# A change to a kernel

A Trainium2 kernel in raw Bass. Each change is traced through the code before it is run; then its result is given, and at the end why.

## The inputs

From the reference program:

~~~python
kernel_name = 'mk_dlrm_tower_d1_rec_r8_937e51'
~~~

The reference program's inputs, by name, type and shape:

~~~text
r_dense_features: float32 [512, 128]
ids: int32 [512, 26]
tbl_0: float32 [1250, 128]
tbl_1: float32 [1000, 128]
tbl_2: float32 [1250, 128]
tbl_3: float32 [125000, 128]
tbl_4: float32 [12500, 128]
tbl_5: float32 [1250, 128]
tbl_6: float32 [1000, 128]
tbl_7: float32 [1000, 128]
tbl_8: float32 [12500, 128]
tbl_9: float32 [12500, 128]
tbl_10: float32 [1000, 128]
tbl_11: float32 [1250, 128]
tbl_12: float32 [12500, 128]
tbl_13: float32 [1000, 128]
tbl_14: float32 [12500, 128]
tbl_15: float32 [1000, 128]
tbl_16: float32 [1000, 128]
tbl_17: float32 [1250, 128]
tbl_18: float32 [12500, 128]
tbl_19: float32 [12500, 128]
tbl_20: float32 [1250, 128]
tbl_21: float32 [1000, 128]
tbl_22: float32 [1000, 128]
tbl_23: float32 [12500, 128]
tbl_24: float32 [1000, 128]
tbl_25: float32 [1000, 128]
W_top1: float32 [607, 512]
b_top1: float32 [512]
W_top2: float32 [512, 256]
b_top2: float32 [256]
W_top3: float32 [256, 1]
~~~

## The kernel

This version passes the check below.

~~~python
from contextlib import ExitStack
from itertools import combinations
import numpy as np
import concourse.bass as bass
from concourse import mybir
ALU = mybir.AluOpType
ACT = mybir.ActivationFunctionType
F32 = mybir.dt.float32
F32R = mybir.dt.float32r
I32 = mybir.dt.int32
U32 = mybir.dt.uint32
P = 128
BATCH, DIM, TABLES = 512, 128, 26
TILES = BATCH // P
FEATURES = TABLES + 1
H1, H2 = 512, 256
ROWS = [1250, 1000, 1250, 125000, 12500, 1250, 1000, 1000, 12500, 12500, 1000, 1250, 12500,
        1000, 12500, 1000, 1000, 1250, 12500, 12500, 1250, 1000, 1000, 12500, 1000, 1000]
ONEHOT = [1, 6, 7, 10, 13, 15, 16, 21, 22, 24, 25]
GATHERED = [t for t in range(TABLES) if t not in ONEHOT]
NOH, NG = len(ONEHOT), len(GATHERED)
CHUNKS = 8
PADDED_ROWS = P * CHUNKS
PARTS = 2
SLOT_FEATURE = [1 + t for t in ONEHOT] + [1 + t for t in GATHERED] + [0]
DENSE_SLOT = FEATURES - 1
AGAIN = [DENSE_SLOT] + [DENSE_SLOT - 4 + g for g in range(4)]
SLOTS = FEATURES + len(AGAIN)
VECTORS = 12
SINGLES = FEATURES - 2 * VECTORS
SINGLES_AT = 9
QUADS = P // 4
UNITS = [(0, 8), (8, 8), (16, 8), (24, 8)]
BLOCKS = 3
CLASSES = VECTORS // BLOCKS
SCALAR_MOVES = (2, 3)
GROUP = 4
GROUPS = [list(range(g, min(g + GROUP, NG - GROUP) if g < NG - GROUP else NG)) for g in (NG - GROUP, *range(0, NG - GROUP, GROUP))]
RING = 4
GROUP_BEHIND = {1: 1, 3: 1, 5: 1, 7: 1, 8: 1, 9: 1}
EARLY_GROUPS = sum(GROUP_BEHIND.values())
WARM_UP = 7
HALVES = 2
SPREAD_REGION = {"vector": 0, "scalar": 1}
EARLY_REGION = 1
SCALAR_SPREADS = 2
SCALAR_CHUNKS = 1
FILL = 10
REST = 256
RESTING_TILES = 2
LATE_TILE = TILES - 1
FINE = (LATE_TILE,)
BIAS_BY_TENSOR = (LATE_TILE,)
PARTS_OF_H1 = [[(0, 1), (2, 3)]] * (TILES - 1) + [[(0, 1), (2,), (3,)]]
def halves_of(t):
    return 1 if t in FINE else 2
def cast_pieces(i):
    return HALVES if i == 0 else 1
def cast_number(i, piece):
    return sum(cast_pieces(k) for k in range(i)) + piece
def vector_of(slot):
    return SINGLES_AT + slot if slot < SINGLES else (slot - SINGLES) // 2
def plan_pairs():
    rows_of = [[f] + [FEATURES + n for n, g in enumerate(AGAIN) if g == f] for f in range(FEATURES)]
    pair_at = {}
    def place(pair, seen):
        for a, b in (pair, pair[::-1]):
            for r in rows_of[a]:
                cell = (r, vector_of(b))
                if cell in seen:
                    continue
                seen.add(cell)
                if cell not in pair_at or place(pair_at[cell][0], seen):
                    pair_at[cell] = (pair, b)
                    return True
        return False
    for pair in combinations(range(FEATURES), 2):
        assert place(pair, set())
    return pair_at
PAIR_AT = plan_pairs()
def plan_steps():
    groups = [("group", t, g) for t in range(TILES) for g in range(len(GROUPS))]
    def take(n):
        out = groups[:n]
        del groups[:n]
        return out
    steps = [("bcast", 0), ("bcast", 1), ("fill",), ("cast", 0, 0), ("mark", 0, 0), ("low", 0, 0), ("cast", 0, 1), ("mark", 0, 1), ("low", 0, 1)]
    steps += [("cast", 1, 0), ("mark", 1, 0), ("low", 1, 0), ("mark", 1, 1)]
    for i in range(NOH):
        n = i + 2
        if n < NOH:
            steps.append(("cast", n, 0))
        steps.append(("onehot", i))
        if i % 2 or i == NOH - 1:
            steps.append(("pair", i // 2))
        if i == NOH - 1:
            steps.append(("pair_rest", i // 2))
        if n < NOH:
            steps += [("bcast", n), ("mark", n, 0), ("low", n, 0), ("mark", n, 1)]
        if i == 0:
            steps.append(("dense",))
        steps += take(GROUP_BEHIND.get(i, 0))
    def gram(t, u):
        return [("gram", t, u)]
    def grams(t):
        return [("gram", t, u) for u in range(len(UNITS))]
    def moves(t, parts=range(4)):
        return [("moves", t, j) for j in parts]
    def layer1(t):
        return [step for part in range(len(PARTS_OF_H1[t])) for step in (("head", t, part), ("layer1", t, part))]
    def heads(t):
        return [("head", t, part) for part in range(len(PARTS_OF_H1[t]))]
    def products(t):
        return [("layer1", t, part) for part in range(len(PARTS_OF_H1[t]))]
    steps += gram(0, 0) + take(1) + gram(0, 1) + take(1) + gram(0, 2) + gram(0, 3) + [("sum",)] + moves(0)
    steps += grams(1) + moves(1) + layer1(0) + take(4) + [("layer2", 0)] + grams(2)
    steps += moves(2) + layer1(1) + take(1) + [("layer2", 1)] + take(1) + layer1(2) + [("layer2", 2)] + take(1)
    steps += [("bias", 3)] + heads(3) + take(1)
    steps += [("group_rest", *steps[-1][1:])] + grams(3) + moves(3)
    return steps + products(3) + [("layer2", 3), ("turn",)]
STEPS = plan_steps()
USES = [s for s in STEPS if s[0] in ("onehot", "group", "layer1", "layer2", "turn")]
USE = {s: n for n, s in enumerate(USES)}
LAST_PAIR = ("pair", (NOH - 1) // 2)
LAST_GROUP = ("group", LATE_TILE, len(GROUPS) - 1)
def evicted_by(s):
    if s[0] == "pair_rest":
        return ("vector",)
    if s[0] in ("dense", "pair", "group_rest", "turn"):
        return ("scalar",)
    if s[0] == "group":
        return ("vector",) if s[1] > 1 and s[2] in (0, 2) else ("scalar",)
    if s[0] == "layer1":
        return ("vector",) if s[2] == 1 else ("scalar",)
    return ("vector",) if s[0] == "layer2" else ()
EVICTIONS = {engine: [s for s in STEPS if engine in evicted_by(s)] for engine in ("scalar", "vector")}
def evictions_until(engine, s):
    return EVICTIONS[engine].index(s) + 1
def early_group(s):
    return s[0] == "group" and s[1] * len(GROUPS) + s[2] < EARLY_GROUPS
def late_group(s):
    return s[0] == "group" and s[1] == LATE_TILE and s[2] >= len(GROUPS) - 2
def first_touches():
    touched = [("layer1" if s[0] == "head" else "layer2", *s[1:]) if s[0] in ("head", "bias") else s for s in STEPS]
    return list(dict.fromkeys(s for s in touched if s in USE))
def plan_banks():
    bank_of, ring = {}, 0
    for s in first_touches():
        if early_group(s) or late_group(s):
            bank_of[s] = ("gram", (s[1] * len(GROUPS) + s[2]) % 2)
        else:
            bank_of[s] = ("ring", ring % RING)
            ring += 1
    emptied_by, holder = {}, {}
    for s in first_touches():
        if late_group(s):
            continue
        if bank_of[s] in holder:
            before = holder[bank_of[s]]
            if before[0] == "onehot":
                before = ("pair", before[1] // 2)
            if before in (LAST_PAIR, LAST_GROUP):
                before = (f"{before[0]}_rest", *before[1:])
            emptied_by[s] = before
        holder[bank_of[s]] = s
    return bank_of, emptied_by
BANK_OF, FREED_WITH = plan_banks()
def build(nc, dense_t, dense_qj_t, masks, ids_cols, ids_rows, tables, w_pairs, w_dense_a, w_dense_b, b1, w2, b2, w3, out):
    ctx = ExitStack()
    with ctx:
        def sb(name, shape, dt=F32):
            return ctx.enter_context(nc.sbuf_tensor(name, shape, dt))
        def sem(name):
            return ctx.enter_context(nc.semaphore(name))
        idx = sb("idx", [P, TILES * TABLES], I32)
        ids_in = sb("ids_in", [NOH, BATCH], I32)
        ids_r = sb("ids_r", [NOH, BATCH], F32R)
        pick = sb("pick", [NOH, NOH], F32R)
        row = sb("row", [P, CHUNKS])
        minus_row = sb("minus_row", [P, CHUNKS])
        ident = sb("ident", [P, P])
        warm = sb("warm", [P, 2])
        rest = sb("rest", [P, REST])
        gath = sb("gath", [P, LATE_TILE, NG, DIM])
        xT = sb("xT", [P, TILES, QUADS, 4, SLOTS])
        table = sb("table", [P, 3, CHUNKS * DIM])
        parts = sb("parts", [P, 2, PARTS, CHUNKS * DIM], F32R)
        distance = sb("distance", [P, 2, BATCH])
        ids_bc = sb("ids_bc", [P, 2, BATCH], I32)
        onehot = sb("onehot", [P, 2, CHUNKS, BATCH], F32R)
        overlaid = sb("overlaid", [P, VECTORS + SINGLES], I32)
        stage = sb("stage", [P, 2, 2, VECTORS, QUADS])
        pairs = sb("pairs", [P, 2, BLOCKS, P])
        wp = sb("wp", [P, BLOCKS, H1])
        wd = sb("wd", [P, 3, H1])
        denseT = sb("denseT", [P, BATCH])
        dense_qj = sb("dense_qj", [P, BATCH])
        b1_sb = sb("b1_sb", [P, H1 // P])
        w2_sb = sb("w2_sb", [P, H1 // P, H2])
        b2_bc = sb("b2_bc", [P, H2])
        ones = sb("ones", [1, P])
        w3_bc = sb("w3_bc", [P, H2])
        h1T = sb("h1T", [P, 2, H1 // P, P])
        h2 = sb("h2", [P, H2])
        h2w = sb("h2w", [P, H2])
        y = sb("y", [P, TILES])
        y_rows = sb("y_rows", [TILES, P])
        bank = [ctx.enter_context(nc.psum_tensor(f"bank{i}", [P, 2, 512], F32)) for i in range(RING // 2)]
        gram = [ctx.enter_context(nc.psum_tensor(f"gram{i}", [P, 2, 512], F32)) for i in range(len(UNITS) // 2)]
        idx_loaded = sem("idx_loaded")
        ids_loaded = sem("ids_loaded")
        ids_rounded = sem("ids_rounded")
        pick_ready = sem("pick_ready")
        bcast_full = {"scalar": sem("bcast_full_for_scalar"), "vector": sem("bcast_full_for_vector")}
        ids_bc_loaded = [sem(f"ids_bc_loaded{i}") for i in range(NOH)]
        table_loaded = [sem(f"table_loaded{i}") for i in range(NOH)]
        denseT_loaded = sem("denseT_loaded")
        dense_qj_loaded = sem("dense_qj_loaded")
        warm_zeroed = sem("warm_zeroed")
        wd_loaded = sem("wd_loaded")
        wp_loaded = sem("wp_loaded")
        b1_loaded = sem("b1_loaded")
        w2_loaded = sem("w2_loaded")
        b2_loaded = sem("b2_loaded")
        w3_loaded = sem("w3_loaded")
        rows_in = [[sem(f"rows_in{p}_{g}") for g in range(len(GROUPS))] for p in range(TILES)]
        rested = sem("rested")
        ident_zeroed = sem("ident_zeroed")
        ident_ready = sem("ident_ready")
        row_ready = sem("row_ready")
        minus_row_ready = sem("minus_row_ready")
        odd_overlaid = sem("odd_overlaid")
        wd_summed = sem("wd_summed")
        distance_ready = sem("distance_ready")
        onehots_ready = {"scalar": sem("onehots_by_scalar"), "vector": sem("onehots_by_vector")}
        high_ready = sem("high_ready")
        parts_ready = sem("parts_ready")
        bank_full = sem("bank_full")
        freed = {"scalar": sem("freed_by_scalar"), "vector": sem("freed_by_vector")}
        gram_full = sem("gram_full")
        base_copied = sem("base_copied")
        masks_loaded = sem("masks_loaded")
        staged = sem("staged")
        moved = {"scalar": sem("moved_by_scalar"), "vector": sem("moved_by_vector")}
        ones_ready = sem("ones_ready")
        biased = sem("biased")
        y_turned = sem("y_turned")
        y_stored = sem("y_stored")
        block = ctx.enter_context(nc.Block())
        def gathered(t, s):
            if t < LATE_TILE:
                return gath[:, t, s, :]
            return table[:, s // CHUNKS, s % CHUNKS * DIM:(s % CHUNKS + 1) * DIM]
        def bank_at(s):
            where, n = BANK_OF[s]
            if where == "ring":
                return bank[n // 2][:, n % 2, :]
            return gram[EARLY_REGION][:, n, :]
        @block.sync
        def _(sp):
            sp.dma_start(idx[:], ids_cols).then_inc(idx_loaded, 16)
            def load_table(i):
                if i >= 3:
                    sp.wait_ge(parts_ready, cast_number(i - 2, 0))
                sp.dma_start(table[:, i % 3, :], tables[ONEHOT[i]].rearrange("(p c) d -> p (c d)", c=CHUNKS)
                             ).then_inc(table_loaded[i], 16)
            def spread_ids(i):
                if i >= SCALAR_SPREADS + 2:
                    sp.wait_ge(onehots_ready["scalar"], HALVES * SCALAR_CHUNKS * (i - 1))
                sp.dma_start(ids_bc[:, i % 2, :], ids_rows[i:i + 1, :].broadcast_to([P, BATCH])
                             ).then_inc(ids_bc_loaded[i], 16)
            load_table(0)
            load_table(1)
            spread_ids(2)
            load_table(2)
            sp.dma_start(dense_qj[:], dense_qj_t).then_inc(dense_qj_loaded, 16)
            for i in range(3, NOH):
                load_table(i)
                spread_ids(i)
            sp.dma_start(denseT[:], dense_t).then_inc(denseT_loaded, 16)
            sp.dma_start(wd[:, 0, :], w_dense_a).then_inc(wd_loaded, 16)
            sp.dma_start(wd[:, 1, :], w_dense_b).then_inc(wd_loaded, 16)
            sp.dma_start(overlaid[:], masks).then_inc(masks_loaded, 16)
            sp.dma_start(wp[:], w_pairs).then_inc(wp_loaded, 16)
            sp.dma_start(b1_sb[:], b1).then_inc(b1_loaded, 16)
            sp.dma_start(w2_sb[:], w2).then_inc(w2_loaded, 16)
            sp.dma_start(b2_bc[:], b2.broadcast_to([P, H2])).then_inc(b2_loaded, 16)
            sp.dma_start(w3_bc[:], w3.broadcast_to([P, H2])).then_inc(w3_loaded, 16)
            sp.wait_ge(y_turned, 1)
            sp.dma_start(out.rearrange("(t p) o -> t (p o)", t=TILES), y_rows[:]).then_inc(y_stored, 16)
            sp.wait_ge(y_stored, 16)
        @block.gpsimd
        def _(pool):
            nc.gpsimd.memset(ident[:], 0.0).then_inc(ident_zeroed, 1)
            pool.wait_ge(ident_zeroed, 1)
            nc.gpsimd.affine_select(out=ident[:], in_=ident[:], compare_op=ALU.not_equal, fill=1.0, base=0,
                                    pattern=[[-1, P]], channel_multiplier=1).then_inc(ident_ready, 1)
            nc.gpsimd.iota(row[:], [[1, CHUNKS]], base=0, channel_multiplier=CHUNKS,
                           allow_small_or_imprecise_dtypes=True).then_inc(row_ready, 1)
            nc.gpsimd.iota(minus_row[:], [[-1, CHUNKS]], base=0, channel_multiplier=-CHUNKS,
                           allow_small_or_imprecise_dtypes=True).then_inc(minus_row_ready, 1)
            pool.wait_ge(idx_loaded, 16)
            for t in range(TILES):
                if t == LATE_TILE:
                    pool.wait_ge(parts_ready, cast_number(NOH, 0))
                for g, group in enumerate(GROUPS):
                    for s in group:
                        nc.gpsimd.indirect_dma_start(
                            gathered(t, s), None, tables[GATHERED[s]],
                            bass.IndirectOffsetOnAxis(
                                idx[:, t * TABLES + GATHERED[s]:t * TABLES + GATHERED[s] + 1].bitcast(U32), 0),
                        ).then_inc(rows_in[t][g], 16)
                    if t < RESTING_TILES:
                        nc.gpsimd.memset(rest[:], 0.0).then_inc(rested, 1)
                        pool.wait_ge(rested, len(GROUPS) * t + g + 1)
        def unit_columns(s, slots, vectors):
            _, t, u = s
            first_quad, quads = UNITS[u]
            n = halves_of(t)
            return (stage[:, t % 2, 0:n, vectors, first_quad:first_quad + quads],
                    gram[u // 2][:, u % 2, 0:quads * n * FEATURES].rearrange("p (q j c) -> p j c q", j=n, c=FEATURES
                                                                             )[:, :, slots, :])
        def overlay_mask(columns, halves, quads):
            n = columns.stop - columns.start
            return overlaid[:, columns].unsqueeze(1).unsqueeze(3).broadcast_to([P, halves, n, quads])
        def bcast_bank(i, engine):
            return gram[SPREAD_REGION[engine]][:, i % 2, :]
        def scalar_ids(i):
            return bcast_bank(i, "scalar") if i < SCALAR_SPREADS else ids_bc[:, i % 2, :]
        def half_chunks(half):
            n = CHUNKS // HALVES
            chunks = list(range(half * n, half * n + n))
            return chunks[:n - SCALAR_CHUNKS], chunks[n - SCALAR_CHUNKS:]
        def cast_columns(i, piece):
            n = CHUNKS * DIM // cast_pieces(i)
            return slice(piece * n, piece * n + n)
        def moves(s, classes):
            _, t, j = s
            for k in classes:
                yield (pairs[32 * k:32 * k + 32, t % 2, :, QUADS * j:QUADS * j + QUADS],
                       stage[32 * j:32 * j + 32, t % 2, j % halves_of(t), BLOCKS * k:BLOCKS * k + BLOCKS, :])
        def pair_slots(s, first_tile, tiles):
            first = 2 * s[1]
            both = min(2, NOH - first)
            n = slice(first_tile * P, (first_tile + tiles) * P)
            return (xT[:, first_tile:first_tile + tiles, :, :, first:first + both].rearrange("p t q j s -> p (t q j) s"),
                    bank[s[1] % (RING // 2)][:, 0:both, n].rearrange("p s n -> p n s"))
        def group_slots(s, first_quad, quads):
            _, t, g = s
            n = len(GROUPS[g])
            firsts = [NOH + GROUPS[g][0]]
            if firsts[0] in AGAIN:
                firsts.append(FEATURES + AGAIN.index(firsts[0]))
            for s0 in firsts:
                yield (xT[:, t, first_quad:first_quad + quads, :, s0:s0 + n].rearrange("p q j s -> p (q j) s"),
                       bank_at(s)[:, 0:n * P].rearrange("p (s n) -> p n s", s=n)[:, 4 * first_quad:4 * (first_quad + quads), :])
        def hidden(s):
            _, t, part = s
            for n, c in enumerate(PARTS_OF_H1[t][part]):
                yield h1T[:, t % 2, c, :], bank_at(s)[:, n * P:(n + 1) * P], b1_sb[:, c:c + 1]
        @block.scalar
        def _(act):
            act.dma_start(ids_in[:], ids_rows).then_inc(ids_loaded, 16)
            act.wait_ge(warm_zeroed, 1)
            nc.scalar.activation(warm[:, 1:2], warm[:, 0:1], ACT.Abs)
            act.wait_ge(minus_row_ready, 1)
            for s in STEPS:
                if s in USE and "scalar" in evicted_by(s):
                    act.wait_ge(bank_full, USE[s] + 1)
                if s[0] == "cast":
                    _, i, piece = s
                    act.wait_ge(table_loaded[i], 16)
                    if i >= 2:
                        act.wait_ge(bank_full, USE[("onehot", i - 2)] + 1)
                    c = cast_columns(i, piece)
                    nc.scalar.copy(parts[:, i % 2, 0, c], table[:, i % 3, c]).then_inc(high_ready, 1)
                elif s[0] == "mark":
                    _, i, half = s
                    if half == 0:
                        if i < SCALAR_SPREADS:
                            act.wait_ge(bcast_full["scalar"], i + 1)
                        else:
                            act.wait_ge(ids_bc_loaded[i], 16)
                    for k, c in enumerate(half_chunks(half)[1]):
                        n = (HALVES * i + half) * SCALAR_CHUNKS + k
                        if n >= 2:
                            act.wait_ge(onehots_ready["scalar"], n - 1)
                        nc.scalar.activation(distance[:, n % 2, :], scalar_ids(i), ACT.Abs,
                                             bias=minus_row[:, c:c + 1]).then_inc(distance_ready, 1)
                        act.wait_ge(distance_ready, n + 1)
                        nc.scalar.activation(onehot[:, i % 2, c, :], distance[:, n % 2, :], ACT.Relu, bias=1.0,
                                             scale=-1.0).then_inc(onehots_ready["scalar"], 1)
                elif s[0] == "gram":
                    n = len(UNITS) * s[1] + s[2]
                    act.wait_ge(gram_full, n + 1)
                    t, u = s[1:]
                    if t >= 2 and u == 0:
                        act.wait_ge(moved["vector"], t - 1)
                    dst, src = unit_columns(s, slice(SINGLES, FEATURES, 2), slice(0, VECTORS))
                    nc.scalar.copy(dst, src).then_inc(base_copied, 1)
                elif s[0] == "moves":
                    _, t, j = s
                    if j == 0:
                        if t >= 2:
                            act.wait_ge(bank_full, USE[("layer1", t - 2, 1)] + 1)
                        act.wait_ge(staged, len(UNITS) * (t + 1))
                    for dst, src in moves(s, SCALAR_MOVES):
                        last = nc.scalar.copy(dst, src)
                    if j == 3:
                        last.then_inc(moved["scalar"], 1)
                elif s[0] == "layer1" and "scalar" in evicted_by(s):
                    if s == ("layer1", 0, 0):
                        act.wait_ge(b1_loaded, 16)
                    if s[1] >= 2:
                        act.wait_ge(bank_full, USE[("layer2", s[1] - 2)] + 1)
                    for dst, src, bias in hidden(s):
                        last = nc.scalar.activation(dst, src, ACT.Relu, bias=bias)
                    last.then_inc(freed["scalar"], 1)
                elif s[0] == "turn":
                    nc.scalar.copy(y_rows[:], bank_at(s)[0:TILES, 0:P]).then_inc(y_turned, 1)
                elif s[0] == "dense":
                    act.wait_ge(dense_qj_loaded, 16)
                    nc.scalar.copy(xT[:, :, :, :, DENSE_SLOT:DENSE_SLOT + 2].rearrange("p t q j s -> p (t q j) s"),
                                   dense_qj[:].unsqueeze(2).broadcast_to([P, BATCH, 2])).then_inc(freed["scalar"], 1)
                elif s[0] == "pair":
                    act.wait_ge(bank_full, USE[("onehot", min(2 * s[1] + 1, NOH - 1))] + 1)
                    dst, src = pair_slots(s, 0, TILES // 2 if s == LAST_PAIR else TILES)
                    nc.scalar.copy(dst, src).then_inc(freed["scalar"], 1)
                elif s[0] == "group" and "scalar" in evicted_by(s):
                    for dst, src in group_slots(s, 0, QUADS // 2 if s == LAST_GROUP else QUADS):
                        last = nc.scalar.copy(dst, src)
                    last.then_inc(freed["scalar"], 1)
                elif s[0] == "group_rest":
                    for dst, src in group_slots(LAST_GROUP, QUADS // 2, QUADS // 2):
                        last = nc.scalar.copy(dst, src)
                    last.then_inc(freed["scalar"], 1)
        @block.vector
        def _(dve):
            nc.vector.memset(warm[:], 0.0).then_inc(warm_zeroed, 1)
            nc.vector.memset(ones[:], 1.0).then_inc(ones_ready, 1)
            dve.wait_ge(ident_ready, 1)
            nc.vector.tensor_copy(pick[:], ident[0:NOH, 0:NOH]).then_inc(pick_ready, 1)
            dve.wait_ge(ids_loaded, 16)
            nc.vector.tensor_copy(ids_r[:], ids_in[:]).then_inc(ids_rounded, 1)
            dve.wait_ge(row_ready, 1)
            for s in STEPS:
                if s in USE and "vector" in evicted_by(s):
                    dve.wait_ge(bank_full, USE[s] + 1)
                if s[0] == "low":
                    _, i, piece = s
                    dve.wait_ge(high_ready, cast_number(i, piece) + 1)
                    c = cast_columns(i, piece)
                    nc.vector.tensor_tensor(parts[:, i % 2, 1, c], table[:, i % 3, c],
                                            parts[:, i % 2, 0, c].bitcast(F32), ALU.subtract).then_inc(parts_ready, 1)
                elif s[0] == "mark":
                    _, i, half = s
                    if half == 0:
                        dve.wait_ge(bcast_full["vector"], i + 1)
                    chunks = half_chunks(half)[0]
                    c = slice(chunks[0], chunks[-1] + 1)
                    nc.vector.tensor_tensor(
                        onehot[:, i % 2, c, :],
                        bcast_bank(i, "vector").unsqueeze(1).broadcast_to([P, len(chunks), BATCH]),
                        row[:, c].unsqueeze(2).broadcast_to([P, len(chunks), BATCH]), ALU.is_equal
                    ).then_inc(onehots_ready["vector"], 1)
                elif s[0] == "gram":
                    n = len(UNITS) * s[1] + s[2]
                    if n == 0:
                        dve.wait_ge(masks_loaded, 16)
                    t, u = s[1:]
                    dve.wait_ge(base_copied, n + 1)
                    quads = UNITS[u][1]
                    dst, src = unit_columns(s, slice(SINGLES + 1, FEATURES, 2), slice(0, VECTORS))
                    nc.vector.copy_predicated(dst, overlay_mask(slice(0, VECTORS), halves_of(t), quads), src).then_inc(odd_overlaid, 1)
                    dve.wait_ge(odd_overlaid, n + 1)
                    dst, src = unit_columns(s, slice(0, SINGLES), slice(SINGLES_AT, SINGLES_AT + SINGLES))
                    nc.vector.copy_predicated(dst, overlay_mask(slice(VECTORS, VECTORS + SINGLES), halves_of(t), quads), src
                                              ).then_inc(staged, 1)
                elif s[0] == "moves":
                    _, t, j = s
                    if j == 0:
                        if t >= 2:
                            dve.wait_ge(bank_full, USE[("layer1", t - 2, 1)] + 1)
                        dve.wait_ge(staged, len(UNITS) * (t + 1))
                    for dst, src in moves(s, [k for k in range(CLASSES) if k not in SCALAR_MOVES]):
                        last = nc.vector.tensor_copy(dst, src)
                    if j == 3:
                        last.then_inc(moved["vector"], 1)
                elif s[0] == "layer1" and "vector" in evicted_by(s):
                    if s == ("layer1", 0, 1):
                        dve.wait_ge(b1_loaded, 16)
                    if s[1] >= 2:
                        dve.wait_ge(bank_full, USE[("layer2", s[1] - 2)] + 1)
                    for dst, src, bias in hidden(s):
                        last = nc.vector.tensor_scalar(dst, src, bias, 0.0, ALU.add, ALU.max)
                    last.then_inc(freed["vector"], 1)
                elif s[0] == "layer2":
                    t = s[1]
                    if t == 0:
                        dve.wait_ge(w3_loaded, 16)
                    else:
                        dve.wait_ge(freed["vector"], evictions_until("vector", ("layer2", t - 1)))
                    before_relu = bank_at(s)[:, 0:H2]
                    if t not in BIAS_BY_TENSOR:
                        if t == 0:
                            dve.wait_ge(b2_loaded, 16)
                        before_relu = h2[:]
                        nc.vector.tensor_tensor(h2[:], bank_at(s)[:, 0:H2], b2_bc[:], ALU.add).then_inc(biased, 1)
                        dve.wait_ge(biased, t + 1)
                    nc.vector.scalar_tensor_tensor(out=h2w[:], in0=before_relu, scalar=0.0, in1=w3_bc[:],
                                                   op0=ALU.max, op1=ALU.mult, accum_out=y[:, t:t + 1]
                                                   ).then_inc(freed["vector"], 1)
                elif s[0] == "pair_rest":
                    dve.wait_ge(freed["scalar"], evictions_until("scalar", LAST_PAIR))
                    dst, src = pair_slots(LAST_PAIR, TILES // 2, TILES // 2)
                    nc.vector.tensor_copy(dst, src).then_inc(freed["vector"], 1)
                elif s[0] == "group" and "vector" in evicted_by(s):
                    for dst, src in group_slots(s, 0, QUADS):
                        last = nc.vector.tensor_copy(dst, src)
                    last.then_inc(freed["vector"], 1)
                elif s[0] == "sum":
                    dve.wait_ge(wd_loaded, 32)
                    nc.vector.tensor_tensor(wd[:, 2, :], wd[:, 0, :], wd[:, 1, :], ALU.add).then_inc(wd_summed, 1)
        @block.tensor
        def _(pe):
            def wait_evicted(engine, s):
                pe.wait_ge(freed[engine], evictions_until(engine, s))
            def wait_slots(t, u):
                groups = [("group", t, g) for g in range(len(GROUPS))]
                for engine, evictions in EVICTIONS.items():
                    last = [s for s in evictions if s[0] in ("dense", "pair") or s in groups or
                            (s[0] == "pair_rest" and t >= TILES // 2) or
                            (s[0] == "group_rest" and t == LATE_TILE and UNITS[u][0] >= QUADS // 2)]
                    if last:
                        wait_evicted(engine, last[-1])
            pe.wait_ge(ident_ready, 1)
            for _ in range(WARM_UP):
                nc.tensor.transpose(bank[0][:, 0, 0:P], ident[:], ident[:])
            for s in STEPS:
                if s in USE:
                    dst = bank_at(s)
                    if s in FREED_WITH and s[0] != "layer1" and s != ("layer2", LATE_TILE):
                        for engine in evicted_by(FREED_WITH[s]):
                            wait_evicted(engine, FREED_WITH[s])
                if s[0] == "bcast":
                    i = s[1]
                    if i == 0:
                        pe.wait_ge(pick_ready, 1)
                        pe.wait_ge(ids_rounded, 1)
                    for engine in ("vector", "scalar") if i < SCALAR_SPREADS else ("vector",):
                        nc.tensor.matmul(bcast_bank(i, engine), pick[:, i:i + 1].broadcast_to([NOH, P]),
                                         ids_r[:], start=True, stop=True).then_inc(bcast_full[engine], 1)
                if s[0] == "fill":
                    for _ in range(FILL):
                        nc.tensor.transpose(bank[0][:, 0, 0:P], ident[:], ident[:])
                if s[0] == "onehot":
                    i = s[1]
                    for c in range(CHUNKS):
                        if c % (CHUNKS // HALVES) == 0:
                            half = HALVES * i + c // (CHUNKS // HALVES)
                            pe.wait_ge(onehots_ready["scalar"], SCALAR_CHUNKS * (half + 1))
                            pe.wait_ge(onehots_ready["vector"], half + 1)
                            piece = c // (CHUNKS // HALVES)
                            if piece < cast_pieces(i):
                                pe.wait_ge(parts_ready, cast_number(i, piece) + 1)
                        for part in range(PARTS):
                            last = nc.tensor.matmul(dst, parts[:, i % 2, part, c * DIM:(c + 1) * DIM],
                                                    onehot[:, i % 2, c, :],
                                                    start=(c == 0 and part == 0),
                                                    stop=(c == CHUNKS - 1 and part == PARTS - 1))
                    last.then_inc(bank_full, 1)
                elif s[0] == "group":
                    _, t, g = s
                    if late_group(s):
                        pe.wait_ge(staged, len(UNITS) * t)
                    pe.wait_ge(rows_in[t][g], 16 * len(GROUPS[g]))
                    for n, slot in enumerate(GROUPS[g]):
                        last = nc.tensor.transpose(dst[:, n * P:(n + 1) * P], gathered(t, slot), ident[:])
                    last.then_inc(bank_full, 1)
                elif s[0] == "gram":
                    _, t, u = s
                    n = len(UNITS) * t + u
                    wait_slots(t, u)
                    first_quad, quads = UNITS[u]
                    if t == 0 and u // 2 == EARLY_REGION:
                        wait_evicted("scalar", [s for s in EVICTIONS["scalar"] if early_group(s)][-1])
                    if t >= 1:
                        pe.wait_ge(staged, n - len(UNITS) + 1)
                    n = halves_of(t)
                    for q in range(quads):
                        for j in range(0, 4, n):
                            items = xT[:, t, first_quad + q, j:j + n, :]
                            last = nc.tensor.matmul(
                                gram[u // 2][32 * j:32 * (j + n), u % 2, q * n * FEATURES:(q + 1) * n * FEATURES],
                                items, items[:, :, 0:FEATURES], start=True, stop=True)
                    last.then_inc(gram_full, 1)
                elif s[0] == "bias":
                    pe.wait_ge(b2_loaded, 16)
                    pe.wait_ge(ones_ready, 1)
                    for engine in evicted_by(FREED_WITH[("layer2", s[1])]):
                        wait_evicted(engine, FREED_WITH[("layer2", s[1])])
                    nc.tensor.matmul(bank_at(("layer2", s[1]))[:, 0:H2], ones[:], b2_bc[0:1, :], start=True, stop=False)
                elif s[0] == "head":
                    _, t, part = s
                    if (t, part) == (0, 0):
                        pe.wait_ge(wd_summed, 1)
                        pe.wait_ge(denseT_loaded, 16)
                    dst = bank_at(("layer1", t, part))
                    for engine in evicted_by(FREED_WITH[("layer1", t, part)]):
                        wait_evicted(engine, FREED_WITH[("layer1", t, part)])
                    for n, c in enumerate(PARTS_OF_H1[t][part]):
                        nc.tensor.matmul(dst[:, n * P:(n + 1) * P], wd[:, 2, c * P:(c + 1) * P],
                                         denseT[:, t * P:(t + 1) * P], start=(n == 0), stop=False,
                                         skip_group_check=True)
                elif s[0] == "layer1":
                    _, t, part = s
                    if t == 0:
                        pe.wait_ge(wp_loaded, 16)
                    for engine in moved:
                        pe.wait_ge(moved[engine], t + 1)
                    for n, c in enumerate(PARTS_OF_H1[t][part]):
                        for r in range(BLOCKS):
                            last = nc.tensor.matmul(dst[:, n * P:(n + 1) * P], wp[:, r, c * P:(c + 1) * P],
                                                    pairs[:, t % 2, r, :], start=False,
                                                    stop=(r == BLOCKS - 1), skip_group_check=True)
                    last.then_inc(bank_full, 1)
                elif s[0] == "layer2":
                    t = s[1]
                    if t == 0:
                        pe.wait_ge(w2_loaded, 16)
                    for part, blocks in enumerate(PARTS_OF_H1[t]):
                        wait_evicted(evicted_by(("layer1", t, part))[0], ("layer1", t, part))
                        for c in blocks:
                            last = nc.tensor.matmul(dst[:, 0:H2], h1T[:, t % 2, c, :], w2_sb[:, c, :],
                                                    start=(c == 0 and t not in BIAS_BY_TENSOR),
                                                    stop=(c == H1 // P - 1))
                    last.then_inc(bank_full, 1)
                elif s[0] == "turn":
                    wait_evicted("vector", ("layer2", TILES - 1))
                    nc.tensor.matmul(dst[0:TILES, 0:P], y[:], ident[:], start=True, stop=True).then_inc(bank_full, 1)
def pair_rows():
    first = np.cumsum([0] + [FEATURES - 1 - f for f in range(FEATURES - 1)])
    rows = np.full((P, BLOCKS), -1)
    for (r, m), (pair, _) in PAIR_AT.items():
        lo, hi = sorted(SLOT_FEATURE[slot] for slot in pair)
        rows[32 * (m // BLOCKS) + r, m % BLOCKS] = DIM + first[lo] + hi - lo - 1
    assert sorted(rows[rows >= 0]) == list(range(DIM, DIM + FEATURES * (FEATURES - 1) // 2))
    return rows
def overlay_masks():
    slots = list(range(SINGLES + 1, FEATURES, 2)) + list(range(SINGLES))
    masks = np.zeros((SLOTS, len(slots)), np.int32)
    for (r, m), (_, column) in PAIR_AT.items():
        if column in slots:
            masks[r, slots.index(column)] = 1
    return np.tile(masks, (4, 1))
def kernel(**inputs):
    import concourse.bacc as bacc
    from concourse.bass_utils import run_bass_kernel_spmd
    w1 = np.asarray(inputs["W_top1"])
    ids = np.asarray(inputs["ids"])
    rows = pair_rows()
    w_pairs = np.zeros((P, BLOCKS, H1), w1.dtype)
    w_pairs[rows >= 0] = w1[rows[rows >= 0]]
    arrays = {
        "dense_t": np.asarray(inputs["r_dense_features"]).T,
        "dense_qj": np.asarray(inputs["r_dense_features"]).reshape(TILES, 4, QUADS, DIM).transpose(3, 0, 2, 1
                                                                                              ).reshape(DIM, BATCH),
        "masks": overlay_masks(),
        "ids_cols": ids.reshape(TILES, 4, QUADS, TABLES).transpose(2, 1, 0, 3).reshape(P, TILES * TABLES),
        "ids_rows": ids.T[ONEHOT].reshape(NOH, TILES, 4, QUADS).transpose(0, 1, 3, 2).reshape(NOH, BATCH),
        **{f"tbl_{t}": np.asarray(inputs[f"tbl_{t}"]) for t in GATHERED},
        **{f"tbl_{t}": np.pad(np.asarray(inputs[f"tbl_{t}"]), ((0, PADDED_ROWS - ROWS[t]), (0, 0))) for t in ONEHOT},
        "w_pairs": w_pairs,
        "w_dense_a": w1[:DIM],
        "w_dense_b": w1[-DIM:],
        "b1": np.asarray(inputs["b_top1"]).reshape(H1 // P, P).T,
        "w2": np.asarray(inputs["W_top2"]).reshape(H1 // P, P, H2).transpose(1, 0, 2),
        "b2": np.asarray(inputs["b_top2"]).reshape(1, H2),
        "w3": np.asarray(inputs["W_top3"]).reshape(1, H2),
    }
    arrays = {f"in_{k}": np.ascontiguousarray(v) for k, v in arrays.items()}
    nc = bacc.Bacc("TRN2", target_bir_lowering=False, num_devices=1)
    aps = {k[3:]: nc.dram_tensor(k, v.shape, mybir.dt.from_np(v.dtype), kind="ExternalInput").ap()
           for k, v in arrays.items()}
    out = nc.dram_tensor("out", (BATCH, 1), F32, kind="ExternalOutput").ap()
    build(nc, aps["dense_t"], aps["dense_qj"], aps["masks"], aps["ids_cols"], aps["ids_rows"], [aps[f"tbl_{t}"] for t in range(TABLES)],
          aps["w_pairs"], aps["w_dense_a"], aps["w_dense_b"], aps["b1"], aps["w2"], aps["b2"], aps["w3"], out)
    return run_bass_kernel_spmd(nc, [arrays], core_ids=[0]).results[0]["out"]
~~~

## The check

Each version is built for the chip and then run in the instruction-level simulator with its race detector on. The run must end, and the outputs must be finite and agree with the reference within bounds. A version can fail by a data race, a semaphore race, a deadlock, NaN or inf, wrong values, a read of memory that it has not written, or a refusal by the build. The simulator fills memory that was never written with NaN and refuses most reads of bytes that still belong to an earlier tile. The race detector takes semaphore waits and drains, with what follows from them, as order. Queue order serves between TensorE's matmuls and transposes, except in the row-tile case below; on another engine it does not order a compute instruction's write after an earlier compute instruction's read, whatever the distance. It also counts as data races, when nothing orders them, two engines on one PSUM bank and 32-partition quadrant, reads included; two matmuls from different row tiles of one tiling mode into one bank and quadrant; and two Pool instructions in which different Q7 cores both read or both write the same 16 partitions, the cores being counted from each operand's start partition. A wait on an engine's compute instruction covers its earlier compute instructions. Most reads of SBUF or PSUM bytes last written under another tensor's name are refused, padding included.

## Change 1, to the kernel above

~~~diff
--- before.py
+++ after.py
@@ -37,7 +37,7 @@
 GROUP = 4
 GROUPS = [list(range(g, min(g + GROUP, NG - GROUP) if g < NG - GROUP else NG)) for g in (NG - GROUP, *range(0, NG - GROUP, GROUP))]
 RING = 4
-GROUP_BEHIND = {1: 1, 3: 1, 5: 1, 7: 1, 8: 1, 9: 1}
+GROUP_BEHIND = {1: 1, 3: 1, 5: 1, 7: 1, 8: 1, 9: 1, NOH - 1: 2}
 EARLY_GROUPS = sum(GROUP_BEHIND.values())
 WARM_UP = 7
 HALVES = 2
@@ -49,11 +49,8 @@
 REST = 256
 RESTING_TILES = 2
 LATE_TILE = TILES - 1
-FINE = (LATE_TILE,)
 BIAS_BY_TENSOR = (LATE_TILE,)
 PARTS_OF_H1 = [[(0, 1), (2, 3)]] * (TILES - 1) + [[(0, 1), (2,), (3,)]]
-def halves_of(t):
-    return 1 if t in FINE else 2
 def cast_pieces(i):
     return HALVES if i == 0 else 1
 def cast_number(i, piece):
@@ -100,8 +97,6 @@
         if i == 0:
             steps.append(("dense",))
         steps += take(GROUP_BEHIND.get(i, 0))
-    def gram(t, u):
-        return [("gram", t, u)]
     def grams(t):
         return [("gram", t, u) for u in range(len(UNITS))]
     def moves(t, parts=range(4)):
@@ -112,11 +107,10 @@
         return [("head", t, part) for part in range(len(PARTS_OF_H1[t]))]
     def products(t):
         return [("layer1", t, part) for part in range(len(PARTS_OF_H1[t]))]
-    steps += gram(0, 0) + take(1) + gram(0, 1) + take(1) + gram(0, 2) + gram(0, 3) + [("sum",)] + moves(0)
-    steps += grams(1) + moves(1) + layer1(0) + take(4) + [("layer2", 0)] + grams(2)
-    steps += moves(2) + layer1(1) + take(1) + [("layer2", 1)] + take(1) + layer1(2) + [("layer2", 2)] + take(1)
-    steps += [("bias", 3)] + heads(3) + take(1)
-    steps += [("group_rest", *steps[-1][1:])] + grams(3) + moves(3)
+    steps += grams(0) + [("sum",)] + moves(0) + grams(1) + take(2) + layer1(0) + take(2) + moves(1)
+    steps += [("layer2", 0)] + grams(2) + moves(2) + layer1(1) + take(1) + [("layer2", 1)] + take(1) + layer1(2)
+    steps += take(1) + [("bias", 3)] + take(1)
+    steps += [("group_rest", *steps[-1][1:])] + grams(3) + moves(3) + [("layer2", 2)] + heads(3)
     return steps + products(3) + [("layer2", 3), ("turn",)]
 STEPS = plan_steps()
 USES = [s for s in STEPS if s[0] in ("onehot", "group", "layer1", "layer2", "turn")]
@@ -140,6 +134,8 @@
     return s[0] == "group" and s[1] * len(GROUPS) + s[2] < EARLY_GROUPS
 def late_group(s):
     return s[0] == "group" and s[1] == LATE_TILE and s[2] >= len(GROUPS) - 2
+def late_layer1(s):
+    return s[0] == "layer1" and s[1] == LATE_TILE
 def first_touches():
     touched = [("layer1" if s[0] == "head" else "layer2", *s[1:]) if s[0] in ("head", "bias") else s for s in STEPS]
     return list(dict.fromkeys(s for s in touched if s in USE))
@@ -147,13 +143,15 @@
     bank_of, ring = {}, 0
     for s in first_touches():
         if early_group(s) or late_group(s):
-            bank_of[s] = ("gram", (s[1] * len(GROUPS) + s[2]) % 2)
+            bank_of[s] = ("unit", 2 * EARLY_REGION + (s[1] * len(GROUPS) + s[2]) % 2)
+        elif late_layer1(s):
+            bank_of[s] = ("unit", s[2])
         else:
             bank_of[s] = ("ring", ring % RING)
             ring += 1
     emptied_by, holder = {}, {}
     for s in first_touches():
-        if late_group(s):
+        if late_group(s) or late_layer1(s):
             continue
         if bank_of[s] in holder:
             before = holder[bank_of[s]]
@@ -255,7 +253,7 @@
             where, n = BANK_OF[s]
             if where == "ring":
                 return bank[n // 2][:, n % 2, :]
-            return gram[EARLY_REGION][:, n, :]
+            return gram[n // 2][:, n % 2, :]
         @block.sync
         def _(sp):
             sp.dma_start(idx[:], ids_cols).then_inc(idx_loaded, 16)
@@ -316,13 +314,12 @@
         def unit_columns(s, slots, vectors):
             _, t, u = s
             first_quad, quads = UNITS[u]
-            n = halves_of(t)
-            return (stage[:, t % 2, 0:n, vectors, first_quad:first_quad + quads],
-                    gram[u // 2][:, u % 2, 0:quads * n * FEATURES].rearrange("p (q j c) -> p j c q", j=n, c=FEATURES
+            return (stage[:, t % 2, :, vectors, first_quad:first_quad + quads],
+                    gram[u // 2][:, u % 2, 0:quads * 2 * FEATURES].rearrange("p (q j c) -> p j c q", j=2, c=FEATURES
                                                                              )[:, :, slots, :])
-        def overlay_mask(columns, halves, quads):
+        def overlay_mask(columns, quads):
             n = columns.stop - columns.start
-            return overlaid[:, columns].unsqueeze(1).unsqueeze(3).broadcast_to([P, halves, n, quads])
+            return overlaid[:, columns].unsqueeze(1).unsqueeze(3).broadcast_to([P, 2, n, quads])
         def bcast_bank(i, engine):
             return gram[SPREAD_REGION[engine]][:, i % 2, :]
         def scalar_ids(i):
@@ -338,7 +335,7 @@
             _, t, j = s
             for k in classes:
                 yield (pairs[32 * k:32 * k + 32, t % 2, :, QUADS * j:QUADS * j + QUADS],
-                       stage[32 * j:32 * j + 32, t % 2, j % halves_of(t), BLOCKS * k:BLOCKS * k + BLOCKS, :])
+                       stage[32 * j:32 * j + 32, t % 2, j % 2, BLOCKS * k:BLOCKS * k + BLOCKS, :])
         def pair_slots(s, first_tile, tiles):
             first = 2 * s[1]
             both = min(2, NOH - first)
@@ -471,10 +468,10 @@
                     dve.wait_ge(base_copied, n + 1)
                     quads = UNITS[u][1]
                     dst, src = unit_columns(s, slice(SINGLES + 1, FEATURES, 2), slice(0, VECTORS))
-                    nc.vector.copy_predicated(dst, overlay_mask(slice(0, VECTORS), halves_of(t), quads), src).then_inc(odd_overlaid, 1)
+                    nc.vector.copy_predicated(dst, overlay_mask(slice(0, VECTORS), quads), src).then_inc(odd_overlaid, 1)
                     dve.wait_ge(odd_overlaid, n + 1)
                     dst, src = unit_columns(s, slice(0, SINGLES), slice(SINGLES_AT, SINGLES_AT + SINGLES))
-                    nc.vector.copy_predicated(dst, overlay_mask(slice(VECTORS, VECTORS + SINGLES), halves_of(t), quads), src
+                    nc.vector.copy_predicated(dst, overlay_mask(slice(VECTORS, VECTORS + SINGLES), quads), src
                                               ).then_inc(staged, 1)
                 elif s[0] == "moves":
                     _, t, j = s
@@ -586,12 +583,12 @@
                         wait_evicted("scalar", [s for s in EVICTIONS["scalar"] if early_group(s)][-1])
                     if t >= 1:
                         pe.wait_ge(staged, n - len(UNITS) + 1)
-                    n = halves_of(t)
                     for q in range(quads):
-                        for j in range(0, 4, n):
-                            items = xT[:, t, first_quad + q, j:j + n, :]
+                        for half in range(2):
+                            items = xT[:, t, first_quad + q, 2 * half:2 * half + 2, :]
                             last = nc.tensor.matmul(
-                                gram[u // 2][32 * j:32 * (j + n), u % 2, q * n * FEATURES:(q + 1) * n * FEATURES],
+                                gram[u // 2][64 * half:64 * half + 64, u % 2,
+                                             q * 2 * FEATURES:(q + 1) * 2 * FEATURES],
                                 items, items[:, :, 0:FEATURES], start=True, stop=True)
                     last.then_inc(gram_full, 1)
                 elif s[0] == "bias":
@@ -606,8 +603,11 @@
                         pe.wait_ge(wd_summed, 1)
                         pe.wait_ge(denseT_loaded, 16)
                     dst = bank_at(("layer1", t, part))
-                    for engine in evicted_by(FREED_WITH[("layer1", t, part)]):
-                        wait_evicted(engine, FREED_WITH[("layer1", t, part)])
+                    if t == LATE_TILE:
+                        pe.wait_ge(staged, len(UNITS) * t + part + 1)
+                    else:
+                        for engine in evicted_by(FREED_WITH[("layer1", t, part)]):
+                            wait_evicted(engine, FREED_WITH[("layer1", t, part)])
                     for n, c in enumerate(PARTS_OF_H1[t][part]):
                         nc.tensor.matmul(dst[:, n * P:(n + 1) * P], wd[:, 2, c * P:(c + 1) * P],
                                          denseT[:, t * P:(t + 1) * P], start=(n == 0), stop=False,
~~~

### Trace

1. The diff, in order.
   - `GROUP_BEHIND` gains `NOH - 1: 2`, so `EARLY_GROUPS` goes from 6 to 8.
   - `FINE`, `halves_of` and the local `gram` helper go.
   - The step order after the one-hots changes: groups, `moves(1)`, `("layer2", 2)` and `heads(3)` move.
   - `late_layer1` places the tile 3 layer1 outputs in PSUM gram units 0, 1, 2. Bank names become `("unit", n)`, decoded by `gram[n // 2][:, n % 2, :]`.
   - `unit_columns`, `overlay_mask`, `moves` and the PE gram loop always use two halves.
   - The head of tile 3 waits on `staged` instead of an eviction.

2. Counting groups: NG = 15, so GROUPS is [11..14], [0..3], [4..7], [8..10], which gives 16 group steps. The one-hot loop takes 6 + 2 = 8, that is tiles 0 and 1. The tail takes 2, 2, 1, 1, 1, 1 = 8. The last take is (3,3), directly followed by `("group_rest", *steps[-1][1:])`, which therefore names (3,3). All 16 are consumed and the name matches LAST_GROUP.

3. Early banks: `2 * EARLY_REGION + (...) % 2` gives 2 or 3, and `gram[1][:, 0 or 1]` is the same place as before. New groups (1,2) and (1,3) take units 2 and 3. `FREED_WITH` gives (1,0) and (1,1), both evicted by scalar. Does gram(0,2) overwrite a group still being copied out? It runs `wait_evicted("scalar", [...early_group(s)][-1])`, now (1,3), which comes earlier in the scalar list. The same wait stands at gram(0,3). Grams (0,0) and (0,1) use units 0 and 1, last read by the vector marks of one-hots 10 and 9. PE waited for those marks through `onehots_ready["vector"]` within `onehot` 10, before gram(0,0).

4. Ring banks by hand. Onehots take 0..10 mod 4. Then:
   - (2,0) bank 3 after pair 3; (2,1) bank 0 and layer1(0,0) bank 1 after pair 4.
   - layer1(0,1) bank 2 after onehot 10, mapped to `pair_rest` 5.
   - (2,2) bank 3 after (2,0); (2,3) bank 0 after (2,1); layer2 0 bank 1 after layer1(0,0).
   - layer1(1,0) bank 2 after layer1(0,1); layer1(1,1) bank 3 after (2,2).
   - (3,0) bank 0 after (2,3); layer2 1 bank 1 after layer2 0; (3,1) bank 2 after layer1(1,0).
   - layer1(2,0) bank 3 after layer1(1,1); layer1(2,1) bank 0 after (3,0).
   - layer2 3, first touched by bias, bank 1 after layer2 1.
   - layer2 2 bank 2 after (3,1); turn bank 3 after layer1(2,0).

   Each predecessor is evicted in an earlier step, and `evicted_by` names its engine. `pair_rest` on vector itself waits for the scalar half, so one wait covers both readers of bank 2.

5. Does the open bias sum survive the moved layer2 2? Bias starts bank 1 with start=True. Later writes before layer2 3 go to unit 3, the gram units, bank 2 and units 0..2. None touches bank 1, and the Trainium skill's PSUM page limits a `first_mm` clear to the written bank's quadrants.

6. Tile 3 heads in gram units. `pe.wait_ge(staged, len(UNITS) * t + part + 1)` gives 13, 14, 15 for units 0, 1, 2. `staged` rises on vector's second predicated copy of gram(3,u), which follows `odd_overlaid`, which follows `base_copied`, which is the scalar copy. Both readers of that unit are therefore done before the head writes. Part 0 uses 256 columns and the others 128, each within one bank. The first head clears the bits and the second column block overwrites and sets its own. `products(3)` then accumulate with start=False, with no gram matmul after the heads. The tile 3 layer1 steps are absent from `emptied_by`, the generic PE wait excludes layer1, and the tile 3 heads take the `t == LATE_TILE` branch, so no missing key is looked up.

7. Do late groups collide with grams? (3,2) uses unit 2 and (3,3) unit 3, both behind `staged` ≥ 12. Gram(3,2) waits in `wait_slots` for vector's eviction of (3,2). Units 2 and 3 start at quads 16 and 24, so both grams also wait for `group_rest`. Grams (3,0) and (3,1) read quads 0..15, covered by the first half of (3,3) and by the earlier groups' evictions.

8. Shapes for tile 3 grams: the stationary operand is 2 × 32 = 64 columns, the output partitions are 0..63 or 64..127, and N = 2 × 27 = 54. Eight quads use 432 of 512 columns. `unit_columns` now covers both halves of `stage`, with masks broadcast to two. `moves` reads `j % 2`, which matches j = 2·half + (j % 2). `stage` is sized [P, 2, 2, 12, 32], and the base copy writes all 12 vectors before the overlays.

9. Is reuse of `stage` ordered, given that scalar's queue does not order a write after its own read? Scalar writes parity 0 at gram(2,0) after `moved["vector"]` ≥ 1. Its own moves(0) are covered by `gram_full`: PE layer1(0) waited on both `moved` semaphores and precedes gram(2). Gram(3) comes after layer1(1), which waited for both at 2. With `moves(1)` now after layer1(0), it still precedes layer1(1) and gram(3).

10. `pairs` reuse: moves(2) waits for bank_full of layer1(0,1), and moves(3) for layer1(1,1). Both steps are earlier on PE. `h1T`: layer1(2) waits for layer2 0, and layer1(3) waits for layer2 1. The delayed layer2 2 reads parity 0 while layer1(3) writes parity 1. USES comes from the new STEPS, and every PE use increments `bank_full` in that order, so the counts agree.

11. Could the new order form a cycle?
    - Vector runs gram(1), (2,0), layer1(0,1), (2,2), moves(1), layer2 0. PE runs (2,0), (2,1), layer1(0), (2,2), needing moves(0) and vector's eviction of (2,0), all earlier.
    - The tail has vector and scalar run moves(3) before the layer2 2 and layer1(3) evictions. moves(3) needs only staged 16 and layer1(1,1).
    - PE layer2 2 needs the layer1(2) evictions, which precede grams(3). Every wait names an earlier step, or its own, in the order after the one-hots.

12. `biased` and `h2`: layer2 0, 1, 2 occur in order with values 1, 2, 3. Each waits for the previous layer2's release before rewriting `h2` and `h2w`. Layer2 3 waits for layer2 2, so `y` is complete before the turn.

13. Forecast. The riskiest new access is the tile 3 head writing a gram unit that scalar and vector have just read. The `staged` wait at 13, 14, 15, with the `base_copied` chain behind it, closes it. The reordered ring and the removed fine path leave no uncovered access, so a pass is expected.

Verdict before the run: it passes the check (chance of passing: 91 in 100).

### Result

The version passed the check. It also gave the right result on a Trainium2 chip.

## Why change 1 passed

A near version deadlocked:

~~~text
DeadlockException: Deadlock detected!
simulate(): machine quiescent with 9 timeline(s) still parked — deadlock:
  Core 0: PE waits for DVE, DVE waits for PE.
  Core 0: PE is stuck at I-1553 (Matmult, kernel.py:605): freed_by_vector (Sem167) is 11 and must be >= 13. DVE I-789 (TensorScalarPtr, kernel.py:488) would add 1, but comes 1 instruction after I-788, where DVE is stuck; 1 more instruction would add to it.
  Core 0: DVE is stuck at I-788 (EventSemaphore, just before kernel.py:488): bank_full (Sem165) is 36 and must be >= 38. PE I-1561 (Matmult, kernel.py:616) would add 1, but comes 7 instructions after I-1553, where PE is stuck; 4 more instructions would add to it.
[cut]
~~~

From that version to this one:

~~~diff
--- before.py
+++ after.py
@@ -135,4 +135,6 @@
 def late_group(s):
     return s[0] == "group" and s[1] == LATE_TILE and s[2] >= len(GROUPS) - 2
+def late_layer1(s):
+    return s[0] == "layer1" and s[1] == LATE_TILE
 def first_touches():
     touched = [("layer1" if s[0] == "head" else "layer2", *s[1:]) if s[0] in ("head", "bias") else s for s in STEPS]
@@ -142,5 +144,7 @@
     for s in first_touches():
         if early_group(s) or late_group(s):
-            bank_of[s] = ("gram", (s[1] * len(GROUPS) + s[2]) % 2)
+            bank_of[s] = ("unit", 2 * EARLY_REGION + (s[1] * len(GROUPS) + s[2]) % 2)
+        elif late_layer1(s):
+            bank_of[s] = ("unit", s[2])
         else:
             bank_of[s] = ("ring", ring % RING)
@@ -148,5 +152,5 @@
     emptied_by, holder = {}, {}
     for s in first_touches():
-        if late_group(s):
+        if late_group(s) or late_layer1(s):
             continue
         if bank_of[s] in holder:
@@ -250,5 +254,5 @@
             if where == "ring":
                 return bank[n // 2][:, n % 2, :]
-            return gram[EARLY_REGION][:, n, :]
+            return gram[n // 2][:, n % 2, :]
         @block.sync
         def _(sp):
@@ -600,6 +604,9 @@
                         pe.wait_ge(denseT_loaded, 16)
                     dst = bank_at(("layer1", t, part))
-                    for engine in evicted_by(FREED_WITH[("layer1", t, part)]):
-                        wait_evicted(engine, FREED_WITH[("layer1", t, part)])
+                    if t == LATE_TILE:
+                        pe.wait_ge(staged, len(UNITS) * t + part + 1)
+                    else:
+                        for engine in evicted_by(FREED_WITH[("layer1", t, part)]):
+                            wait_evicted(engine, FREED_WITH[("layer1", t, part)])
                     for n, c in enumerate(PARTS_OF_H1[t][part]):
                         nc.tensor.matmul(dst[:, n * P:(n + 1) * P], wd[:, 2, c * P:(c + 1) * P],
~~~

The tail order opens a bank early: `("bias", 3)` starts the tile 3 layer2 sum, and that bank is emptied only at the end. Continuing the ring by the printed rule, layer2 3 takes bank 1, layer2 2 bank 2, then layer1(3,0), (3,1) and (3,2) would take banks 3, 0 and 1. So `("head", 3, 2)` would wait for layer2 3's eviction, which needs that same layer1 part.

The message fits this. The vector evictions are `pair_rest`, four groups, four layer1 and four layer2, 13 in all, and layer2 3 is the thirteenth. PE needs `freed_by_vector` 13 and sees 11, the count after layer2 2. DVE waits for `bank_full` 38, layer1(3,1): 11 one-hots, 16 groups, six layer1 and three layer2 give the 36 reached. PE issues all `heads(3)` before `products(3)`, so it never gets to 37.

Here `elif late_layer1(s): bank_of[s] = ("unit", s[2])` takes the three parts out of the ring. `pe.wait_ge(staged, len(UNITS) * t + part + 1)` makes each head wait for its own unit's last reader (13, 14, 15). That needs only grams(3), which PE has already issued. The rule, that no wait may need an instruction queued behind it, comes from the code's queue order and the message.

The trace in hindsight. The forecast was right. Step 6 decided it, with the bank count of step 4 and the cycle search of step 11. The trace never said what the ring would have done to the third tile 3 head. It did establish that layer2 3 holds bank 1 (steps 4, 5) and that the heads wait on `staged` alone (step 6). Step 11's "Every wait names an earlier step" was sampled rather than listed in full; the pass shows no deadlock in the simulator, and the right result on the chip is a separate run. No step rested on left-out lines.

To carry over. When a change to step order opens an accumulation early in a rotating set of PSUM banks, continue the rotation to that sum's eviction. Check that no bank taken in between has the open sum as its previous holder.
